# A change to a kernel

A Trainium2 kernel in raw Bass. Each change is traced through the code before it is run; then its result is given, and at the end why.

## The inputs

The reference program's inputs, by name, type and shape:

~~~text
L0_attn_hidden_states: float32 [2, 1024, 256]
L0_attn_Wq: float32 [256, 256]
L0_attn_Wk: float32 [256, 256]
L0_attn_Wv: float32 [256, 256]
L0_attn_Wo: float32 [256, 256]
L0_attn_splat_positions: float32 [16, 8, 16]
L0_attn_splat_directions: float32 [16, 8, 16]
L0_attn_splat_log_scales: float32 [16, 8]
L0_attn_splat_log_amplitudes: float32 [16, 8]
L0_attn_directional_strength: float32 []
L0_attn_position_sensitivity: float32 []
L0_attn_gsa_strength: float32 []
L0_ffn_gate_w: float32 [256, 768]
L0_ffn_up_w: float32 [256, 768]
L0_ffn_down_w: float32 [768, 256]
L0_ffn_gate_scale: float32 [768]
L0_ffn_up_scale: float32 [768]
L0_ffn_down_scale: float32 [256]
L1_attn_memory: float32 [256, 128]
L1_attn_Wq: float32 [1024, 256]
L1_attn_Wk: float32 [1024, 128]
L1_attn_Wv: float32 [1024, 128]
L1_attn_Wo: float32 [256, 1024]
L1_attn_log_beta: float32 [8]
L1_attn_g_state: float32 [256]
L1_attn_b_state: float32 [256]
L1_attn_g_mem: float32 [128]
L1_attn_b_mem: float32 [128]
L1_ffn_ln1_w: float32 [256]
L1_ffn_ln2_w: float32 [256]
L1_ffn_kv_d_w: float32 [256, 64]
L1_ffn_q_d_w: float32 [256, 64]
L1_ffn_k_u_w: float32 [64, 128]
L1_ffn_v_u_w: float32 [64, 256]
L1_ffn_q_u_w: float32 [64, 128]
L1_ffn_rope_k_w: float32 [256, 128]
L1_ffn_rope_q_w: float32 [64, 128]
L1_ffn_o_w: float32 [256, 256]
L1_ffn_sh_gate: float32 [256, 128]
L1_ffn_sh_up: float32 [256, 128]
L1_ffn_sh_down: float32 [128, 256]
L1_ffn_r_gate: float32 [7, 256, 128]
L1_ffn_r_up: float32 [7, 256, 128]
L1_ffn_r_down: float32 [7, 128, 256]
L1_ffn_router_w: float32 [256, 7]
L1_ffn_router_b: float32 [7]
~~~

## The kernel

This version passes the check below. Parts that the changes do not touch are left out, as marked.

~~~python
from collections import deque
from contextlib import ExitStack, contextmanager
from itertools import islice
import numpy as np
import concourse.bass as bass
from concourse import mybir
F32 = mybir.dt.float32
F32R = mybir.dt.float32r
BF16 = mybir.dt.bfloat16
U32 = mybir.dt.uint32
ALU = mybir.AluOpType
ACT = mybir.ActivationFunctionType
X_AXIS = mybir.AxisListType.X
P = 128
B, S, D = 2, 1024, 256
# ... lines 16 to 23 left out
HH, NM = 8, 256
MC = NM // P
NE, NR = 8, 7
EPS = 1e-5
# ... lines 28 to 34 stand in the diff
    def __init__(self, nc, ctx, ins, out):
        self.nc, self.ctx, self.ins, self.out = nc, ctx, ins, out
        self.scopes = [ctx]
        self.stages = []
# ... lines 39 to 60 left out
    def ps(self, name, shape, dt=F32):
        self.n += 1
        n = int(np.prod(shape[1:]))
        t = self.scopes[-1].enter_context(self.nc.psum_tensor(f"{name}_{self.n}", [P, -(-n // 512) * 512], dt))
        dims = "abcd"[:len(shape) - 1]
        return t[:, 0:n].rearrange(f"p ({' '.join(dims)}) -> p {' '.join(dims)}",
                                   **dict(zip(dims, shape[1:]))) if len(dims) > 1 else t[:, 0:n]
# ... lines 68 to 92 left out
def products(e, out, pairs):
    last = None
    for n, (lhsT, rhs) in enumerate(pairs):
        last = e.matmul(out, lhsT, rhs, start=n == 0, stop=n == len(pairs) - 1)
# ... lines 97 to 99 left out
class Constants(Stage):
    def __init__(self, k):
        self.k = k
        k.ident = k.sb("ident", [P, P])
# ... lines 104 to 106 left out
        self.made = k.sem("constants")
    def pool(self, e):
        k, step = self.k, Steps(self.made)
# ... lines 110 to 113 left out
        e.wait_ge(self.made, step.n)
        def keep(t, compare, base, pattern, by_row, fill):
            step(e.affine_select(out=t, in_=t, compare_op=compare, fill=fill, base=base, pattern=pattern,
                                 channel_multiplier=by_row))
            e.wait_ge(self.made, step.n)
        keep(k.ident[:], ALU.not_equal, 0, [[-1, P]], 1, 1.0)
        for half in (0, HALF):
# ... lines 121 to 127 left out
        for half in (0, HALF):
            keep(k.mask_by[:, 1], ALU.not_equal, half + HALF - 1, [[0, 2], [0, HALF]], -1, BIG)
class Moments:
# ... lines 131 to 133 left out
        self.mean, self.var, self.half = k.sb("mean", [P, n]), k.sb("var", [P, n]), k.sb("half", [P, n])
# ... lines 135 to 137 left out
    def finish(self, e, step, done, count=1):
        st, mean, var, half = self.st, self.mean, self.var, self.half
        e.wait_ge(step.sem, step.n)
        step(e.tensor_tensor(mean[:], st[:, :, 1], st[:, :, 4], ALU.add))
        step(e.tensor_tensor(half[:], st[:, :, 1], st[:, :, 4], ALU.subtract))
        step(e.tensor_tensor(var[:], st[:, :, 2], st[:, :, 5], ALU.add))
        e.wait_ge(step.sem, step.n)
        step(e.tensor_scalar(mean[:], mean[:], 0.5, None, ALU.mult))
        step(e.tensor_tensor(half[:], half[:], half[:], ALU.mult))
        e.wait_ge(step.sem, step.n)
        step(e.tensor_scalar(half[:], half[:], 0.25, None, ALU.mult))
        e.wait_ge(step.sem, step.n)
        e.scalar_tensor_tensor(var[:], var[:], 1.0 / self.d, half[:], ALU.mult, ALU.add).then_inc(done, 1)
        e.wait_ge(done, count)
def half_root(k, e, var):
    return e.activation(var[:], var[:], ACT.Sqrt, bias=k.eps[:])
class FirstNorm(Stage):
# ... lines 155 to 160 left out
            self.xn = [k.sb("xn", [P, D]) for _ in range(2)]
            self.pt = [k.ps("pt", [P, DC, P]) for _ in range(2)]
# ... lines 163 to 180 left out
    def pe(self, e):
        k = self.k
        e.wait_ge(self.wvl_made, 1)
        for t in range(NT + 1):
            p = t % 2
            if t < NT:
# ... lines 187 to 189 left out
                for c in range(DC):
                    turn = e.transpose(self.pt[p][:, c, :], self.xn[p][:, c * P:(c + 1) * P], k.ident[:])
# ... lines 192 to 217 left out
        k, step = self.k, Steps(self.steps)
# ... lines 219 to 249 left out
        self.pos, self.dirs, self.half = (k.sb(n, [P, DC, P]) for n in ("pos", "dirs", "half"))
# ... lines 251 to 352 left out
        b, step = self.b, Steps(self.b_steps)
# ... lines 354 to 364 left out
        q, step = self.cols, Steps(self.steps)
# ... lines 366 to 429 left out
        self.gs, self.us, self.dsc = k.sb("gs", [P, FC]), k.sb("us", [P, FC]), k.sb("dsc", [P, D])
# ... lines 431 to 438 left out
        for _ in islice(self.left, count):
            pass
    def operations(self, e):
        unit, step = self.unit, Steps(self.steps)
# ... lines 443 to 468 left out
class SwiGLU(Stage):
# ... lines 470 to 476 left out
            self.py = [k.ps("py", [P, D]) for _ in range(2)]
# ... lines 478 to 483 left out
    def pe(self, e):
        w = self.w
        e.wait_ge(w.scales_loaded, 48)
        for i in range(NB + 1):
            x = slice(i * 512, i * 512 + 512)
            for f in range(FC):
# ... lines 490 to 499 left out
                if i and 1 <= f <= 4:
# ... lines 501 to 505 left out
                    products(e, self.py[n % 2][:], [(part[self.slot(i - 1, g)][:, ts], w.dw[:, g, :]) for g in range(FC)
                                                    for part in (self.fh, self.fl)]).then_inc(self.down_in, 1)
# ... lines 508 to 511 left out
    def act(self, e):
        w = self.w
        for m in range(NB * FC + 1):
            if m < NB * FC:
# ... lines 516 to 519 left out
                e.activation(self.sg[b][:], self.pg[b][:], ACT.Silu, scale=w.gs[:, f:f + 1]).then_inc(self.silu_made, 1)
# ... lines 521 to 525 left out
    def dve(self, e):
        k, w = self.k, self.w
        for m in range(NB * FC + 1):
# ... lines 529 to 537 left out
            if m:
# ... lines 539 to 541 left out
                e.tensor_tensor(self.fl[(m - 1) % self.SLOTS][:], self.fz[(m - 1) % 3][:],
                                f32(self.fh[(m - 1) % self.SLOTS][:]), ALU.subtract).then_inc(self.fl_made, 1)
# ... lines 544 to 554 left out
    def pool(self, e):
        k = self.k
        for n in range(NT):
# ... lines 558 to 560 left out
            e.tensor_tensor(k.x[:, n, :], k.x[:, n, :], self.y[n % 2][:], ALU.add).then_inc(self.added, 1)
# ... lines 562 to 565 left out
        for part in self.parts:
            part.pe(e)
    def act(self, e):
        for part in self.parts:
            part.act(e)
    def dve(self, e):
        for part in self.parts:
            part.dve(e)
    def pool(self, e):
        for part in self.parts:
            part.pool(e)
    def sp(self, e):
        for part in self.parts:
# ... lines 579 to 582 left out
class AttentionOperands:
    def __init__(self, k, kinds, scope, early):
        self.early = early
# ... lines 586 to 592 left out
        self.qs = [k.sb_right(scope, "queries", [P, 2, S], F32R) for _ in range(early)]
# ... lines 594 to 596 left out
        for _ in range(self.early, 3):
# ... lines 598 to 606 left out
    def load(self, k, e, g):
        p = g % 3
        for w, (_, tile, at, first) in enumerate(self.of):
            u, q, keys = self.head(g, w), self.qs[p][:, tile, :], self.ks[p][:, tile, :]
            for t, r, src, n in ((q, 0, k.rec_q, 32), (q, 32, k.rec_q, 16), (keys, 0, k.rec_k, 16), (keys, 16, k.rec_k, 32)):
                e.dma_start(f32(t[at + r:at + r + n, :]), src[u, first:first + n, :]).then_inc(self.loaded[p], 16)
class AttentionStart(Stage):
    def __init__(self, k, t, records):
        self.k, self.t, self.records = k, t, records
        self.made = k.sem("made")
    def clear(self, e):
# ... lines 618 to 629 stand in the diff
        operands.others(k)
        self.negmax = [k.sb("negmax", [P, 2, 4, QT]) for _ in range(2)]
        self.rows = [k.sb("rows", [4 * QT, P], F32R) for _ in range(2)]
        self.probs = [k.sb("probs", [P, 4, block_width(*block)]) for block in BLOCKS]
        self.weighed = [k.sb("weighed", [P, 512]) for _ in range(2)]
        self.rec = [k.sb("rec", [P, 4, 4]) for _ in range(2)]
        self.tmp = [k.sb("tmp", [P, 4, 4, HD]) for _ in range(2 if operands.nk == 2 else 0)]
        self.px = [k.ps("px", [P, 2, 512]) for _ in range(2)]
# ... lines 638 to 644 stand in the diff
        self.k, self.ops, self.t, self.records = k, operands, t, records
        self.order = self.ORDERS[operands.nk]
        self.vals, self.heads = k.vals, k.heads
# ... lines 648 to 650 left out
        self.place_made = k.sem("place_made")
# ... lines 652 to 667 left out
        return max(n for n, (_, block) in enumerate(self.steps) if block == i)
# ... lines 669 to 673 left out
    def schedule(self):
# ... lines 675 to 678 left out
        for g in range(groups):
            ahead = self.maxima(g + 1) if g + 1 < groups else iter(())
            values += [(g, i) for i in range(n)]
            scores, halves = iter(self.steps), {"d": [(g - 1, 1), (g, 0)], "t": [(g - 1, 1), (g, 0)]}
            for later in range(g + 2 if g else self.ops.early, min(g + 3, groups)):
                yield "load", later, None, None
            for what in self.order if g else self.first():
# ... lines 686 to 695 left out
                elif what in "dt":
                    of, half = halves[what].pop(0)
                    if of >= 0:
                        yield "drain" if what == "d" else "turn", of, None, half
# ... lines 700 to 702 left out
        yield "drain", groups - 1, None, 1
        yield "turn", groups - 1, None, 1
    def first(self):
        order = self.order
        for _ in range(order[:order.index("d")].count("v")):
# ... lines 708 to 710 left out
        out, scores, late = "", 0, 0
        for what in order:
# ... lines 713 to 715 left out
            if what == "r":
                out += "m" * late
                late = 0
            out += what
            if what == "s":
                scores += 1
                if scores >= 16 and late:
                    out += "m"
                    late -= 1
        return out
    def width(self, i):
        half, j = self.blocks[i]
        return block_width(half, j), j >= 4 * half
    def sp(self, e):
        k, tl, t = self.k, self.ops, self.t
# ... lines 731 to 737 stand in the diff
                    self.records.wait_stored(e)
                tl.load(k, e, g)
            elif what == "rows":
                e.wait_ge(self.x_read, self.places(g, "rows", None))
                rows = f32(tl.qs[g % 3][STACK:STACK + HALF + 1:HALF, :, :]).rearrange("r w (t q) -> r (w t) q", t=QT)
                e.dma_start(rows, f32(t.rows[g % 2][:])).then_inc(self.row_sent, 16)
        for p in range(3):
            e.wait_ge(self.loaded[p], 16 * tl.PARTS * len(range(p, tl.groups, 3)))
        e.wait_ge(self.row_sent, 16 * tl.groups)
    def places(self, g, what, arg):
        at = self.units.index((what, g, None, arg))
# ... lines 749 to 755 stand in the diff
            if what in ("max", "rows", "turn"):
                places += 1
            if what == "max":
                width, parts = arg
                diag = [t * P + P == c + width for t, c in parts][0]
                if g > maxed:
                    e.wait_ge(self.loaded[p], 16 * ops.PARTS * (g // 3 + 1))
                    maxed = g
# ... lines 764 to 769 stand in the diff
                            at = HALF * n
                            to = px[:, n, 0:len(parts) * width].rearrange("p (s k) -> p s k", k=width)
                            e.matmul(to[:, :, width - P + HALF * side:width - HALF + HALF * side],
                                     k.mask_of[at:at + HALF, side, :], k.mask_by[at:at + HALF, side, 0:len(parts), :],
                                     start=side == 0, stop=False, skip_group_check=True)
                for s, (t, c) in enumerate(parts):
                    for n in range(2):
                        _, tile, at, _ = ops.of[w + n]
                        x = e.matmul(px[:, n, s * width:(s + 1) * width], ops.qs[p][at:at + STACK, tile, t * P:(t + 1) * P],
                                     ops.ks[p][at:at + STACK, tile, c:c + width], start=fresh and not diag, stop=True,
                                     skip_group_check=True)
                x.then_inc(self.x_in, 1)
            elif what == "rows":
                e.wait_ge(self.max_whole, g + 1)
                e.wait_ge(self.x_read, places - 1)
                e.matmul(px[0:4 * QT, 0, 0:P], tl.negmax[g % 2][:, 0].rearrange("p w t -> p (w t)"), k.ident[:],
                         start=True, stop=True).then_inc(self.x_in, 1)
            elif what == "scores":
                _, tile, at, _ = ops.of[w]
# ... lines 789 to 793 left out
                if scores >= 3:
                    e.wait_ge(self.exp_made, scores - 2)
                fresh = not ops.adds(w)
                e.matmul(tl.pss[scores % 3][:, 512 - width:512], ops.ks[p][at:at + STACK + 1, tile, j * P:(j + 1) * P],
                         ops.qs[p][at:at + STACK + 1, tile, q1 - width:q1], start=fresh, stop=True,
                         skip_group_check=not fresh).then_inc(self.scored, 1)
                scores += 1
            elif what == "values":
                half, j = self.blocks[arg]
                width, diag = self.width(arg)
                e.wait_ge(self.exp_made, 48 * g + self.last_step(arg) + 1)
                if diag:
                    e.wait_ge(self.cut, self.cuts(g, arg))
# ... lines 807 to 813 left out
            elif what == "turn":
                e.wait_ge(self.po_read, 2 * g + arg + 1)
                e.wait_ge(self.x_read, places - 2)
# ... lines 817 to 821 left out
    def act(self, e):
        tl, n = self.t, len(self.blocks)
        scores = 0
        for what, g, w, arg in self.units:
            if what == "scores":
                width, _ = self.width(arg)
                e.wait_ge(self.scored, scores + 1)
                if g:
                    e.wait_ge(self.summed, n * (g - 1) + arg + 1)
# ... lines 831 to 833 left out
            elif what == "drain":
                e.wait_ge(self.summed, n * g + 4 * (2 * arg + 1))
                if g:
                    e.wait_ge(self.x_in, self.places(g - 1, "turn", arg))
                e.activation(tl.weighed[arg][:], tl.po[:], ACT.Copy).then_inc(self.po_read, 1)
    def dve(self, e):
        tl = self.t
        places, turns, rec, most_steps = 0, 0, Steps(self.rec_steps), Steps(self.max_steps)
        for what, g, w, arg in self.units:
# ... lines 843 to 845 left out
            if what == "max":
# ... lines 847 to 849 left out
                e.wait_ge(self.x_in, places)
# ... lines 851 to 858 left out
            elif what == "rows":
                most = tl.negmax[g % 2]
                e.wait_ge(self.x_read, places - 1)
                least = e.tensor_tensor(most[:, 0, :, 4:QT], most[:, 0, :, 4:QT], most[:, 1, :, 0:4], ALU.min)
                if self.ops.nk == 2:
                    most_steps(least)
                    e.wait_ge(self.max_steps, most_steps.n)
                    e.tensor_tensor(most[:, 0, 3::-2, :], most[:, 0, 3::-2, :], most[:, 0, 0:3:2, :],
                                    ALU.subtract).then_inc(self.max_whole, 1)
                else:
                    least.then_inc(self.max_whole, 1)
                e.wait_ge(self.x_in, places)
                if g >= 2:
                    e.wait_ge(self.row_sent, 16 * (g - 1))
                e.tensor_copy(tl.rows[g % 2][:], px[0:4 * QT, 0, 0:P]).then_inc(self.x_read, 1)
            elif what == "turn":
                e.wait_ge(self.x_in, places)
# ... lines 876 to 878 left out
                part = tl.rec[turns % 2]
                rec(e.reciprocal(part[:], ov[:, :, :, HD]))
                e.wait_ge(self.rec_steps, rec.n)
                if self.ops.nk == 2:
                    rec(e.tensor_tensor(part[:], part[:], self.k.blend[:], ALU.mult))
                    e.wait_ge(self.rec_steps, rec.n)
                    out = tl.tmp[turns % 2][:]
                else:
                    if turns == 0:
                        self.records.wait_stored(e)
                    out = self.heads[:, 4 * g:4 * g + 4, 4 * arg:4 * arg + 4, :].rearrange("p w t d -> p t w d")
                e.tensor_tensor(out, ov[:, :, :, 0:HD], part[:].unsqueeze(3).to_broadcast([P, 4, 4, HD]),
                                ALU.mult).then_inc(self.x_read, 1)
                turns += 1
    def pool(self, e):
# ... lines 894 to 899 stand in the diff
            if what == "scores":
                width, diag = self.width(arg)
                if diag and steps % 48 == self.last_step(arg):
                    block = tl.probs[arg][:, :, 0:P]
# ... lines 904 to 907 left out
            elif what == "turn":
                if self.ops.nk == 2:
                    e.wait_ge(self.x_read, self.places(g, "turn", arg))
                    tmp = tl.tmp[turns % 2]
                    out = self.heads[:, 2 * g:2 * g + 2, 4 * arg:4 * arg + 4, :].rearrange("p w t d -> p t w d")
                    e.tensor_tensor(out, tmp[:, :, 0:2, :], tmp[:, :, 2:4, :], ALU.add).then_inc(self.head_out, 1)
                turns += 1
class OutputAndMemory(Stage):
# ... lines 916 to 932 left out
                self.py = [k.ps("py", [P, 2, D]) for _ in range(3)]
# ... lines 934 to 947 left out
    def pe(self, e):
        k = self.k
        def turn(t):
            e.wait_ge(self.o_made, t + 1)
            if t >= 3:
                e.wait_ge(self.added, t - 2)
            for c in range(DC):
                x = e.transpose(self.py[t % 3][:, 0, c * P:(c + 1) * P], self.o[t % 4][:, c * P:(c + 1) * P], k.ident[:])
            x.then_inc(self.turned, 1)
# ... lines 957 to 964 left out
        for t in range(NT):
# ... lines 966 to 968 left out
            products(e, self.py[t % 3][:, 1], [(self.ot[t % 4][:, c, :], self.w[:, c, :])
                                               for c in range(DC)]).then_inc(self.y_in, 1)
# ... lines 971 to 992 left out
    def act(self, e):
        k = self.k
        for t in range(NT):
# ... lines 996 to 1001 left out
            if t >= 4:
                e.wait_ge(self.y_in, t - 3)
# ... lines 1004 to 1024 left out
    def dve(self, e):
        k = self.k
        mem, of_x, of_h = Steps(self.mem_steps), Steps(self.x_steps), Steps(self.h_steps)
        for t in range(NT):
# ... lines 1029 to 1032 left out
            if t == 14:
# ... lines 1034 to 1038 left out
                for m in range(MC):
                    e.tensor_scalar(self.mn[:, m, :], self.mem[:, m, :], self.mm.mean[:, m:m + 1], self.mm.var[:, m:m + 1],
                                    ALU.subtract, ALU.mult).then_inc(self.mem_normed, 1)
            e.wait_ge(self.y_in, t + 1)
            e.tensor_tensor(k.x[:, t, :], k.x[:, t, :], self.py[t % 3][:, 1], ALU.add).then_inc(self.added, 1)
# ... lines 1044 to 1047 left out
        e.tensor_scalar(self.mt[:], self.pa[0][0][:, 0], self.gm[:], self.bm[:], ALU.mult, ALU.add).then_inc(self.mt_made, 1)
# ... lines 1049 to 1061 left out
        for h in range(HH):
            for t in (2 * h, 2 * h + 1):
                e.tensor_scalar(k.h[:, t, :], k.x[:, t, :], self.mx.mean[:, t:t + 1], self.mx.var[:, t:t + 1],
                                ALU.subtract, ALU.mult).then_inc(self.h_made, 1)
            e.wait_ge(self.folded, h + 1)
            e.tensor_copy(k.to_out[:, h], self.pa[h % 2][2][:]).then_inc(self.c_out, 1)
# ... lines 1068 to 1077 left out
        e.tensor_tensor(k.rms[:], mean[:], var[:], ALU.add).then_inc(self.h_squares, 1)
        for n, root in enumerate((k.hop_scale, k.rms)):
            e.wait_ge(self.h_roots, n + 1)
            of_h(e.reciprocal(root[:], root[:]))
    def pool(self, e):
        for t in range(NT):
            if t >= 4:
                e.wait_ge(self.turned, t - 3)
            e.tensor_copy(self.o[t % 4][:].rearrange("p (h d) -> p h d", h=H),
# ... lines 1087 to 1093 stand in the diff
        self.n = self.CHAINS * self.GROUPS * self.STEPS
        chains = range(self.CHAINS)
        with k.scope():
            self.gs, self.bs = k.sb("gs", [P, DC]), k.sb("bs", [P, DC])
            self.carry, self.share, self.spread = k.sb("carry", [P, 128]), k.sb("share", [P, 8]), k.sb("spread", [P, 8])
            self.xn = [k.sb("xn", [P, D]) for _ in range(2)]
            self.xt = [k.sb("xt", [P, 2, DC, P]) for _ in chains]
            self.sw = [k.sb("sw", [P, 2, HH, NM]) for _ in range(self.CHAINS + 1)]
            self.ra, self.rp = [k.sb("ra", [P, NM, 2]) for _ in range(7)], [k.sb("rp", [P, NM, 2]) for _ in range(6)]
            self.top = [k.sb("top", [P, 16, 8]) for _ in chains]
            self.sums = k.sb("sums", [P, 16, 8])
            self.st = [[k.sb("st", [P, self.PAIRS, 6]) for _ in range(2)] for _ in chains]
            self.z = [[k.sb("z", [P, 16]) for _ in range(2)] for _ in chains]
            self.neg, self.tau, self.m2, self.root, self.rec, self.step, self.inv, self.w, self.y = (
                [k.sb(n, [P, 16]) for _ in chains] for n in "neg tau m2 root rec step inv w y".split())
            self.pss = [k.ps("pss", [P, 4, NM]) for _ in range(2)]
            self.pt = [k.ps("pt", [P, 4, P]) for _ in range(2)]
            self.pz = [k.ps("pz", [P, D]) for _ in range(2)]
        (self.loaded, self.consts, self.tau_made, self.xn_made, self.state_in, self.xt_made, self.scored, self.s_made, self.top_made,
         self.ra_made, self.rp_made, self.ra_read, self.rp_read, self.cut_made, self.turned, self.wt_made,
         self.y_in, self.y_out, self.math) = k.sems(
            "loaded consts tau_made xn_made state_in xt_made scored s_made top_made ra_made rp_made ra_read rp_read cut_made "
            "turned wt_made y_in y_out math")
        self.neg_made, self.asked, self.root_made = ([k.sem(n) for _ in chains] for n in "neg_made asked root_made".split())
        self.move_made = [k.sem("move_made") for _ in chains]
        self.summed, self.spread_made, self.pool_steps = k.sems("summed spread_made pool_steps")
    def tile(self, g, i):
        return 2 * (g % 4 + 4 * (g // 12)) + i
    def rounds(self, beat):
        return [(beat - 1 - r, r) for r in (2, 1, 0) if 0 <= beat - 1 - r < self.n]
    def ends(self, g):
        return 0 <= g < self.n and g // 4 % 3 == 2
    def begins(self, g):
# ... lines 1127 to 1132 stand in the diff
        return self.sw[g % 5][:, i, h, c * P:(c + 1) * P]
    def sp(self, e):
        e.dma_start(self.gs[:], self.k.ins["g_state"]).then_inc(self.loaded, 16)
        e.dma_start(self.bs[:], self.k.ins["b_state"]).then_inc(self.loaded, 16)
        e.wait_ge(self.loaded, 32)
    def pe(self, e):
        e.drain()
        k = self.k
        def turn(g, q):
            n = 8 * g + q
# ... lines 1143 to 1148 stand in the diff
            x.then_inc(self.turned, 1)
        def scores(g, i, half):
            n, step = 4 * g + 2 * i + half, g // 4 % 3
            if n >= 2:
                e.wait_ge(self.s_made, n - 1)
            if step:
                e.wait_ge(self.wt_made, 8 * (g - 4) + 4 * i + 2 * half + 2)
            else:
                e.wait_ge(self.xt_made, 2 * (g % 4 + 4 * (g // 12)) + i + 1)
            rhs = k.again if step else k.to_scores
            for h in range(4):
                for c in range(2):
# ... lines 1161 to 1206 stand in the diff
        def relus(g, r, q, n):
            c = g % 4
            e.wait_ge(self.neg_made[c], 4 * (g // 4) + r + 1)
# ... lines 1210 to 1215 left out
        def root(g, r):
            c = g % 4
            e.wait_ge(self.asked[c], 3 * (g // 4) + r + 1)
            e.activation(self.root[c][:], self.z[c][0][:] if r == 0 else self.y[c][:], ACT.Sqrt).then_inc(self.root_made[c], 1)
        def square(g, q):
            n = 8 * g + q
            e.wait_ge(self.turned, n + 1)
            e.activation(self.view(g, q).rearrange("p h n -> p (h n)"), self.pt[n % 2][:].rearrange("p a t -> p (a t)"),
                         ACT.Square).then_inc(self.wt_made, 1)
        def scores(g, i, half):
            n = 4 * g + 2 * i + half
            e.wait_ge(self.scored, n + 1)
            if self.ends(g - 5):
                e.wait_ge(self.y_in, self.tile(g - 5, i) + 1)
# ... lines 1230 to 1237 left out
        for beat in self.beats():
            rounds = {r: g for g, r in self.rounds(beat)}
            last = {r: g for g, r in self.rounds(beat - 1)}
# ... lines 1241 to 1247 left out
            if w is not None:
                scores(w, 0, 0)
            for q in range(self.BY_ACT):
                if 1 in rounds:
                    relus(rounds[1], 1, q, ra)
                    ra += 1
            if w is not None:
                scores(w, 0, 1)
            for q in range(self.BY_ACT):
# ... lines 1257 to 1264 stand in the diff
                if 2 in rounds and q < self.PAIRS:
                    cut(rounds[2], q)
                if 2 in rounds and q >= 2:
                    square(rounds[2], q - 2)
                if q == 4:
                    if w is not None:
                        scores(w, 1, 1)
                    if 1 in rounds:
                        root(rounds[1], 1)
    def pool(self, e):
# ... lines 1275 to 1283 left out
        def state(g):
            for i in range(2):
# ... lines 1286 to 1288 left out
                e.tensor_scalar(self.xn[n % 2][:], k.h[:, n, :], k.hop_mean[:, n:n + 1], k.hop_scale[:, n:n + 1],
                                ALU.subtract, ALU.mult).then_inc(self.xn_made, 1)
        def most(g, r):
# ... lines 1292 to 1294 left out
            e.tensor_scalar(self.tau[c][:], self.neg[c][:], -1.0, 0.0, ALU.mult, ALU.add).then_inc(self.tau_made, 1)
# ... lines 1296 to 1308 left out
        def spread(g):
# ... lines 1310 to 1313 left out
            e.tensor_tensor(self.sums[:], self.sums[:], self.spread[:].unsqueeze(1).to_broadcast([P, 16, 8]),
                            ALU.add).then_inc(self.spread_made, 1)
        state(0)
        for beat in self.beats():
            rounds = {r: g for g, r in self.rounds(beat)}
# ... lines 1319 to 1327 left out
    def start(self, e, g):
        e.wait_ge(self.top_made, 16 * (g + 1))
        e.tensor_tensor_scan(self.sums[:].rearrange("p h n -> p (h n)"), self.carry[:],
                             self.top[g % 4][:].rearrange("p h n -> p (h n)"), 0.0, ALU.mult,
                             ALU.add).then_inc(self.summed, 1)
# ... lines 1333 to 1335 left out
    def newton(self, e, g, r, step, read_a, read_p):
# ... lines 1337 to 1340 left out
        neg, m2, root, rec, move, inv, w, y = (t[c][:] for t in (
# ... lines 1342 to 1344 left out
        by_pool = m[:, 2 * self.BY_ACT:]
        step(e.tensor_tensor(by_pool, by_pool, neg[:, 2 * self.BY_ACT:], ALU.add))
        at = step.n
        yield
        e.wait_ge(self.math, at)
        step(e.tensor_tensor(m2, m, m, ALU.mult))
        at = step.n
        yield
        e.wait_ge(self.math, at)
# ... lines 1354 to 1366 stand in the diff
            at = step.n
            step(e.scalar_tensor_tensor(w, m, 2.0, m_old, ALU.mult, ALU.add))
            e.wait_ge(self.move_made[c], 2 * (g // 4) + r)
            step(e.reciprocal(inv, move))
            at_inv = step.n
            yield
            e.wait_ge(self.math, at)
            step(e.tensor_tensor(y, z_old, z, ALU.subtract))
            at = step.n
            yield
            e.wait_ge(self.math, at)
            e.wait_ge(self.math, at_inv)
            step(e.tensor_tensor(y, y, inv, ALU.mult))
            at = step.n
            yield
            e.wait_ge(self.math, at)
            step(e.scalar_tensor_tensor(y, w, -2.0 / 3.0, y, ALU.mult, ALU.add))
            at = step.n
            yield
            e.wait_ge(self.math, at)
            step(e.scalar_tensor_tensor(y, z, -1.0, y, ALU.add, ALU.mult))
            at = step.n
            yield
            e.wait_ge(self.math, at)
            step(e.tensor_tensor(y, y, inv, ALU.mult))
            at = step.n
            yield
            e.wait_ge(self.math, at)
            step(e.scalar_tensor_tensor(y, y, -3.0, m2, ALU.mult, ALU.add))
            at = step.n
            yield
            e.wait_ge(self.math, at)
            e.tensor_scalar(y, y, 0.0, None, ALU.max).then_inc(self.asked[c], 1)
            yield
            e.wait_ge(self.root_made[c], 3 * (g // 4) + r + 1)
            step(e.tensor_tensor(rec, root, m, ALU.add))
            at = step.n
            yield
            e.wait_ge(self.math, at)
            step(e.reciprocal(rec, rec))
            at = step.n
            yield
            e.wait_ge(self.math, at)
            step(e.scalar_tensor_tensor(move, z, -1.0, rec, ALU.add, ALU.mult))
        at = step.n
        yield
        e.wait_ge(self.math, at)
        x = e.scalar_tensor_tensor(neg, move, -1.0 / NM, neg, ALU.mult, ALU.add)
        x.then_inc(self.neg_made[c], 1)
    def dve(self, e):
        e.drain()
        k = self.k
        step = Steps(self.math)
        self.bn_a, self.bn_p = 0, 0
        e.wait_ge(self.loaded, 32)
        e.wait_ge(self.consts, 18)
        def finish(ops):
            for _ in ops:
                pass
        def moments(g, r, between):
            st = self.st[g % 4][r % 2]
            pool, act = range(self.BY_ACT, self.PAIRS), range(self.BY_ACT)
            for q in [*pool, *act] if r == 2 else [*act, *pool]:
                if q < self.BY_ACT:
                    e.wait_ge(self.ra_made, self.bn_a + 1)
                    e.bn_stats(st[:, q, :], self.ra[self.bn_a % 7][:].rearrange("p n h -> p (n h)")).then_inc(self.ra_read, 1)
                    self.bn_a += 1
                else:
                    e.wait_ge(self.rp_made, self.bn_p + 1)
# ... lines 1436 to 1455 stand in the diff
            n = self.tile(g, i)
            e.wait_ge(self.y_in, n + 1)
            e.tensor_tensor(k.x[:, n, :], k.x[:, n, :], self.pz[i][:], ALU.add).then_inc(self.y_out, 1)
        for i in range(2):
            state(0, i)
        late = iter(())
        for beat in self.beats():
            rounds = {r: g for g, r in self.rounds(beat)}
            w = beat if beat < self.n else None
# ... lines 1465 to 1495 stand in the diff
    PARTS = ((0, 0), (1, 0), (0, 1), (1, 1))
    stores_go_on = True
    def __init__(self, k, operands, place):
# ... lines 1499 to 1508 left out
            self.xn = [k.sb("xn", [P, D]) for _ in range(8)]
# ... lines 1510 to 1512 left out
            self.pt = [k.ps("pt", [P, DC, P]) for _ in range(2)]
# ... lines 1514 to 1524 left out
        self.th, self.tl = parts[:4], parts[4:]
    def sp(self, e):
        k, ops = self.k, self.operands
        e.dma_start(self.ln1[:], k.ins["ln1_w"]).then_inc(self.ln_loaded, 16)
        for n, src, _ in self.names:
# ... lines 1530 to 1532 left out
        for i in range(NB):
            for n, (s, c) in enumerate(self.PARTS):
                scratch, h0 = (k.rec_q, k.rec_k)[s], (i // 2) * H + c * 8
                e.wait_ge(self.tl_made, 4 * i + n + 1)
                for r, t in ((0, self.th), (HD, self.tl)):
                    e.dma_start(scratch[h0:h0 + 8, r:r + HD, (i % 2) * 512:(i % 2) * 512 + 512],
                                f32(t[n])).then_inc(self.sent[n], 16)
# ... lines 1540 to 1546 stand in the diff
            e.wait_ge(self.sent[n], 32 * NB)
    def pe(self, e):
        k, hi, lo = self.k, self.hi, self.lo
        def turn(t):
            if t % 8 < 4 and t < 4:
                e.wait_ge(self.xn_by_dve, t + 1)
            else:
                e.wait_ge(self.xn_by_act, t - 3)
            if t >= 2:
                e.wait_ge(self.xl_made, DC * (t - 1))
            for c in range(DC):
                x = e.transpose(self.pt[t % 2][:, c, :], self.xn[t % 8][:, c * P:(c + 1) * P], k.ident[:])
            x.then_inc(self.turned, 1)
# ... lines 1560 to 1570 left out
        def part(i, n):
# ... lines 1572 to 1612 left out
    def act(self, e):
# ... lines 1614 to 1622 left out
        def norm(t):
            if t >= 8:
                e.wait_ge(self.turned, t - 7)
            e.activation(self.xn[t % 8][:], k.h[:, t, :], ACT.Copy, scale=k.rms[:, t:t + 1]).then_inc(self.xn_by_act, 1)
# ... lines 1627 to 1637 left out
        def part(i, n):
# ... lines 1639 to 1651 left out
        for n, _, _ in self.names[1:]:
# ... lines 1653 to 1677 left out
    def dve(self, e):
        k = self.k
        def low(t):
            i, ts = t // 4, slice(t % 4 * P, (t % 4 + 1) * P)
            e.wait_ge(self.xh_made, DC * (t + 1))
            for c in range(DC):
                e.scalar_tensor_tensor(self.xl[i % 2][:, c, ts], self.pt[t % 2][:, c, :], self.ln1[:, c:c + 1],
                                       f32(self.xh[i % 2][:, c, ts]), ALU.mult, ALU.subtract).then_inc(self.xl_made, 1)
        def latents(i):
            e.wait_ge(self.dh_made, i + 1)
            e.tensor_tensor(self.dl[i % 2][:], self.pd[:], f32(self.dh[i % 2][:]), ALU.subtract).then_inc(self.dl_made, 1)
# ... lines 1689 to 1697 left out
        def rest(i, n):
            m = 4 * i + n
            e.wait_ge(self.th_made, m + 1)
            e.scalar_tensor_tensor(self.tl[n], self.ta[m % 2][:], 1.0 if self.PARTS[n][0] else HD ** -0.5,
                                   f32(self.th[n]), ALU.mult, ALU.subtract).then_inc(self.tl_made, 1)
        for t in range(4):
            e.tensor_scalar(self.xn[t][:], k.h[:, t, :], k.rms[:, t:t + 1], None, ALU.mult).then_inc(self.xn_by_dve, 1)
# ... lines 1705 to 1707 left out
        for m, (n, _, _) in enumerate(self.names):
            e.wait_ge(self.hi_made, m + 1)
            e.tensor_tensor(self.lo[n][:], self.raw[n][:], f32(self.hi[n][:]), ALU.subtract).then_inc(self.lo_made, 1)
# ... lines 1711 to 1732 left out
        rest(NB - 1, 3)
    def pool(self, e):
        ops = self.operands
# ... lines 1736 to 1741 stand in the diff
            e.wait_ge(self.tb_made, m + 1)
            e.tensor_tensor(self.ta[m % 2][:], self.ta[m % 2][:], self.tb[m % 2][:], ALU.add).then_inc(self.summed, 1)
class OutputAndExperts(Stage):
    TURN, LOGITS = 9, 11
    def __init__(self, k):
# ... lines 1747 to 1758 left out
            self.xn = [k.sb("xn", [P, D]) for _ in range(8)]
# ... lines 1760 to 1769 left out
                self.pt = [k.ps("pt", [P, DC, P]) for _ in range(2)]
                self.pl = [k.ps("pl", [P, 64]) for _ in range(2)]
            self.pg, self.pu = [k.ps("pg", [P, 512]) for _ in range(2)], [k.ps("pu", [P, 512]) for _ in range(2)]
            self.py = [k.ps("py", [P, D]) for _ in range(4)]
        (self.wo_loaded, self.small_loaded, self.loaded, self.dw_loaded, self.o_made, self.o_turned, self.ot_made,
# ... lines 1775 to 1777 left out
         self.y_in, self.y_read) = k.sems(
# ... lines 1779 to 1791 left out
    def pe(self, e):
        k = self.k
        def turn(t):
            e.wait_ge(self.o_made, t + 1)
            if t >= 4:
                e.wait_ge(self.added, t - 3)
            for c in range(DC):
                x = e.transpose(self.po[t % 4][:, 0, c * P:(c + 1) * P], self.o[t][:, c * P:(c + 1) * P], k.ident[:])
            x.then_inc(self.o_turned, 1)
# ... lines 1801 to 1832 left out
        def down(m):
            i, n, b = m // NE, m % NE, m % 2
            e.wait_ge(self.fused, m + 1)
            for t in range(4):
                if m:
                    e.wait_ge(self.y_read, 4 * (m - 1) + t + 1)
                e.matmul(self.py[t][:], self.hz[b][:, t * P:(t + 1) * P], self.dw[:, n, :], start=True,
                         stop=True).then_inc(self.y_in, 1)
# ... lines 1841 to 1856 left out
    def act(self, e):
        k = self.k
        for u in self.steps_before():
# ... lines 1860 to 1867 left out
            if 0 <= b < NT // 4 and u % 4 == 2:
                e.wait_ge(self.squares, b + 1)
                half_root(k, e, k.rms[:, 4 * b:4 * b + 4]).then_inc(self.root_made, 1)
# ... lines 1871 to 1929 left out
        k, step, stats = self.k, Steps(self.steps), Steps(self.stats)
# ... lines 1931 to 2025 left out
def stages(k):
    first = k.used()
# ... lines 2028 to 2032 left out
    k.h, half = place[:, 0:NT * D].rearrange("p (t d) -> p t d", t=NT), place[:, NT * D:]
    k.hop_mean, k.hop_scale, k.rms = k.sb("hop_mean", [P, NT]), k.sb("hop_scale", [P, NT]), k.sb("rms", [P, NT])
    out = [Constants(k)]
    with ExitStack() as kept:
        with k.scope():
# ... lines 2038 to 2055 left out
            last = OutputAndMemory(k)
# ... lines 2057 to 2071 left out
def two_layer_kernel(nc, ins, out):
    with ExitStack() as ctx:
        k = Kernel(nc, ctx, ins, out)
        todo = stages(k)
# ... lines 2076 to 2187 left out
~~~

## The check

Each version is built for the chip and then run in the instruction-level simulator with its race detector on. The run must end, and the outputs must be finite and agree with the reference within bounds. A version can fail by a data race, a semaphore race, a deadlock, NaN or inf, wrong values, a read of memory that it has not written, or a refusal by the build. The simulator fills memory that was never written with NaN and refuses most reads of bytes that still belong to an earlier tile.

## Change 1, to the kernel above

~~~diff
--- before.py
+++ after.py
@@ -28,7 +28,7 @@
 BIG = -3.0e38
 REC = 64
 HALF = P // 2
-STACK = 48
+STACK = HALF - 1
 def f32(x):
     return x.bitcast(F32)
 class Kernel:
@@ -618,12 +618,13 @@
         t = self.t
         self.records.wait_stored(e)
         for p in range(t.early):
+            e.memset(f32(t.qs[p][:]), 0.0).then_inc(self.made, 1)
             e.memset(f32(t.ks[p][:]), 1.0).then_inc(self.made, 1)
     def sp(self, e):
         t = self.t
         self.records.wait_stored(e)
         for p in range(t.early):
-            e.wait_ge(self.made, p + 1)
+            e.wait_ge(self.made, 2 * (p + 1))
             t.load(self.k, e, p)
 class AttentionTiles:
     def __init__(self, k, operands):
@@ -638,7 +639,7 @@
         self.pss = [k.ps("pss", [P, 512]) for _ in range(3)]
         self.po = k.ps("po", [P, 512])
 class Attention(Stage):
-    ORDERS = {1: "msmssmsvsmsmssvvdsmsmssssmsssmsmssvsmmssvsmssvmssdvsmsmvsssmvssmsmvsmssvsssvrtssstsss", 2: "mmsssmsmmsssvvmssmsssmsssmsdsmssvmsssmvmssvvdmssmsvsmssvssmstsstsmssmssvmsssvvrssvsss"}
+    ORDERS = {1: "mmsssvmssmsvmsssmvsmsssmsssdmssstsmssmvmsssmvsmsvvdssmsmvsssmvmsssmvssmsvsssrtsssvsss", 2: "mmssvmsmssvmssmsvsmsssmsmsssvsmdsssmvsmssmvsmssvsmsvsmssdmsmssvmsssmvsssvrsssttsssvss"}
     CHUNKS = ((P, ((0, 0), (4, 512))), (2 * P, ((1, 0), (5, 512))), (3 * P, ((2, 0),)), (3 * P, ((6, 512),)),
               (512, ((3, 0),)), (512, ((7, 512),)), (512, ((4, 0),)), (512, ((5, 0),)), (512, ((6, 0),)), (512, ((7, 0),)))
     def __init__(self, k, operands, t, records):
@@ -731,7 +732,7 @@
         for what, g, _, _ in self.units:
             if what == "load":
                 if g < 3:
-                    e.wait_ge(self.place_made, g + 1 - tl.early)
+                    e.wait_ge(self.place_made, 2 * (g + 1 - tl.early))
                 else:
                     e.wait_ge(self.scored, 48 * (g - 2))
                 if g == tl.groups // B:
@@ -749,7 +750,7 @@
         return sum(u[0] in ("max", "rows", "turn") for u in self.units[:at + 1])
     def pe(self, e):
         k, tl, ops = self.k, self.t, self.ops
-        places, scores, maxed = 0, 0, -1
+        places, scores, maxed, std_place = 0, 0, -1, {}
         for what, g, w, arg in self.units:
             p = g % 3
             px = tl.px[places % 2]
@@ -764,6 +765,10 @@
                 if places > 2:
                     e.wait_ge(self.x_read, places - 2)
                 fresh = not ops.adds(w)
+                if fresh:
+                    std_place[arg] = places
+                else:
+                    assert places == std_place[arg] + 2
                 if diag and fresh:
                     for side in range(2):
                         for n in range(2):
@@ -894,6 +899,7 @@
         tl, n = self.t, len(self.blocks)
         turns = 0
         for p in range(self.ops.early, 3):
+            e.memset(f32(self.ops.qs[p][:]), 0.0).then_inc(self.place_made, 1)
             e.memset(f32(self.ops.ks[p][:]), 1.0).then_inc(self.place_made, 1)
         steps = 0
         for what, g, w, arg in self.units:
@@ -1087,7 +1093,12 @@
                           self.heads[:, t // QT * H:(t // QT + 1) * H, t % QT, :]).then_inc(self.o_made, 1)
 class Hopfield(Stage):
     CHAINS, GROUPS, STEPS, ROUNDS = 4, 2, 3, 3
-    BY_ACT = 4
+    BY_ACT = 3
+    RESULTS = (((0, 0, 0) + (1,) * 8, (4,) + (1,) * 8, (4,) + (1,) * 8, (4,) + (1,) * 8, (4,) + (1,) * 8, (8,)),
+               ((0,), (16,), (16,), (16, 0, 0) + (2,) * 8))
+    ADDS_EARLY = {12: [(8, 0)], 13: [(8, 1)], 14: [(9, 0), (9, 1)], 15: [(10, 0)], 16: [(10, 1), (11, 0)], 25: [(20, 1)],
+                  26: [(21, 1)]}
+    ADDS_LATE = {16: [(11, 1)], 24: [(20, 0)], 25: [(21, 0)], 26: [(22, 0), (22, 1)], 27: [(23, 0)]}
     PAIRS = 8
     def __init__(self, k):
         self.k = k
@@ -1127,6 +1138,18 @@
         return g < self.n and g // 4 % 3 == 0
     def beats(self):
         return range(self.n + self.CHAINS)
+    def results(self, beat):
+        before, among = [], [[] for _ in range(self.PAIRS + 2)]
+        for last, table in zip((self.n // 2, self.n), self.RESULTS):
+            first = last - self.CHAINS
+            todo = [(g, i, h) for g in range(first, last) for i in range(2) for h in range(HH)]
+            if 0 <= beat - first - 3 < len(table):
+                at = sum(map(sum, table[:beat - first - 3]))
+                counts = table[beat - first - 3]
+                before, at = todo[at:at + counts[0]], at + counts[0]
+                for q, count in enumerate(counts[1:]):
+                    among[q], at = todo[at:at + count], at + count
+        return before, among
     def view(self, g, q):
         return self.sw[g % 5][:, q // 4, 2 * (q % 4):2 * (q % 4) + 2, :]
     def turned_view(self, g, i, h, c):
@@ -1143,6 +1166,8 @@
             e.wait_ge(self.cut_made, n + 1)
             if n >= 2:
                 e.wait_ge(self.wt_made, n - 1)
+            if q < 2 and self.begins(g + 4):
+                e.wait_ge(self.xt_made, self.tile(g + 4, q) + 1)
             for h in range(2):
                 for c in range(2):
                     x = e.transpose(self.pt[n % 2][:, 2 * h + c, :], self.view(g, q)[:, h, c * P:(c + 1) * P], k.ident[:])
@@ -1161,46 +1186,46 @@
                     lhsT = self.turned_view(g - 4, i, 4 * half + h, c) if step else self.xt[g % 4][:, i, c, :]
                     x = e.matmul(self.pss[n % 2][:, h, :], lhsT, rhs[:, 4 * half + h, c, :], start=c == 0, stop=c == 1)
             x.then_inc(self.scored, 1)
-        def result(g, i):
+        def result(g, i, h):
             n = self.tile(g, i)
-            state = max(m for m in range(min(g + 6, self.n)) if self.begins(m))
-            e.wait_ge(self.wt_made, 8 * g + 4 * i + 4)
-            e.wait_ge(self.xt_made, self.tile(state, i) + 1)
-            if n >= 2:
+            e.wait_ge(self.wt_made, 8 * g + 4 * i + h // 2 + 1)
+            if h == 0 and n >= 2:
                 e.wait_ge(self.y_out, n - 1)
-            for h in range(HH):
-                for c in range(2):
-                    x = e.matmul(self.pz[i][:], self.turned_view(g, i, h, c), k.to_out[:, h, c, :],
-                                 start=(h, c) == (0, 0), stop=(h, c) == (HH - 1, 1))
-            x.then_inc(self.y_in, 1)
+            for c in range(2):
+                x = e.matmul(self.pz[i][:], self.turned_view(g, i, h, c), k.to_out[:, h, c, :],
+                             start=(h, c) == (0, 0), stop=(h, c) == (HH - 1, 1))
+            if h == HH - 1:
+                x.then_inc(self.y_in, 1)
         def state(g, i):
             n = self.tile(g, i)
             e.wait_ge(self.xn_made, n + 1)
             if n >= 2:
                 e.wait_ge(self.xt_made, n - 1)
-            if self.ends(g - 6):
-                e.wait_ge(self.y_out, self.tile(g - 6, i) + 1)
+            if g >= 4:
+                e.wait_ge(self.wt_made, 8 * (g - 4))
             for c in range(DC):
-                x = e.transpose(self.pz[i][:, c * P:(c + 1) * P], self.xn[n % 2][:, c * P:(c + 1) * P], k.ident[:])
+                x = e.transpose(self.pt[i][:, c, :], self.xn[n % 2][:, c * P:(c + 1) * P], k.ident[:])
             x.then_inc(self.state_in, 1)
         for i in range(2):
             state(0, i)
         for beat in self.beats():
+            before, among = self.results(beat)
             if beat < self.n:
                 scores(beat, 0, 0)
                 scores(beat, 0, 1)
             if self.begins(beat + 1):
                 for i in range(2):
                     state(beat + 1, i)
+            for part in before:
+                result(*part)
             if beat < self.n:
                 scores(beat, 1, 0)
                 scores(beat, 1, 1)
-            for i in range(2):
-                if self.ends(beat - 4):
-                    result(beat - 4, i)
-                if 0 <= beat - 3 < self.n:
-                    for q in range(4 * i, 4 * i + 4):
-                        turn(beat - 3, q)
+            for q in range(self.PAIRS + 2):
+                if q < self.PAIRS and 0 <= beat - 3 < self.n:
+                    turn(beat - 3, q)
+                for part in among[q]:
+                    result(*part)
     def act(self, e):
         e.drain()
         ra = 0
@@ -1257,8 +1282,8 @@
                 if 0 in rounds:
                     relus(rounds[0], 0, q, ra)
                     ra += 1
-            if 2 in rounds:
-                root(rounds[2], 2)
+                if q == 1 and 2 in rounds:
+                    root(rounds[2], 2)
             if w is not None:
                 scores(w, 1, 0)
             for q in range(self.PAIRS + 2):
@@ -1354,13 +1379,15 @@
         x = e.scalar_tensor_tensor(z, m2, 256.0, st[:, :, 2], ALU.mult, ALU.add)
         if r == 0:
             x.then_inc(self.asked[c], 1)
+            yield
             step(e.reciprocal(rec, m))
+            for _ in range(8):
+                yield
+            e.wait_ge(self.root_made[c], 3 * (g // 4) + 1)
+            step(e.tensor_tensor(root, z, root, ALU.subtract))
             at = step.n
             yield
-            e.wait_ge(self.root_made[c], 3 * (g // 4) + 1)
-            step(e.tensor_tensor(root, z, root, ALU.subtract))
-            yield
-            e.wait_ge(self.math, step.n)
+            e.wait_ge(self.math, at)
             step(e.tensor_tensor(move, root, rec, ALU.mult))
         else:
             step(x)
@@ -1436,20 +1463,21 @@
                     e.bn_stats(st[:, q, :], self.rp[self.bn_p % 6][:].rearrange("p n h -> p (n h)")).then_inc(self.rp_read, 1)
                     self.bn_p += 1
                 next(between, None)
-                next(between, None)
-            finish(between)
-        def largest(g, i, half):
+                if g + r + 1 >= self.n:
+                    next(between, None)
+        def largest(g, i, half, between):
             n = 4 * g + 2 * i + half
             e.wait_ge(self.s_made, n + 1)
             for h in range(4 * half, 4 * half + 4):
                 e.max(self.top[g % 4][:, 8 * i + h, :], self.sw[g % 5][:, i, h, :]).then_inc(self.top_made, 1)
+                next(between, None)
         def state(g, i):
             n = self.tile(g, i)
             e.wait_ge(self.state_in, n + 1)
             if g >= 12:
                 e.wait_ge(self.scored, 4 * (g - 11))
             for c in range(DC):
-                x = e.tensor_scalar(self.xt[g % 4][:, i, c, :], self.pz[i][:, c * P:(c + 1) * P], self.gs[:, c:c + 1],
+                x = e.tensor_scalar(self.xt[g % 4][:, i, c, :], self.pt[i][:, c, :], self.gs[:, c:c + 1],
                                     self.bs[:, c:c + 1], ALU.mult, ALU.add)
             x.then_inc(self.xt_made, 1)
         def result(g, i):
@@ -1465,31 +1493,31 @@
             if 2 in rounds:
                 moments(rounds[2], 2, late)
             finish(late)
+            after = self.newton(e, rounds[2], 2, step, self.bn_a, self.bn_p) if 2 in rounds else iter(())
             if 1 <= beat <= self.n:
                 self.least(e, beat - 1)
-            if self.ends(beat - 5):
-                result(beat - 5, 1)
+            for tile in self.ADDS_EARLY.get(beat, ()):
+                result(*tile)
             if w is not None:
-                largest(w, 0, 0)
-            after = self.newton(e, rounds[2], 2, step, self.bn_a, self.bn_p) if 2 in rounds else iter(())
+                largest(w, 0, 0, after)
             if 1 in rounds:
                 moments(rounds[1], 1, after)
             finish(after)
+            after = self.newton(e, rounds[1], 1, step, self.bn_a, self.bn_p) if 1 in rounds else iter(())
             if self.begins(beat + 1):
                 for i in range(2):
                     state(beat + 1, i)
             if w is not None:
-                largest(w, 0, 1)
-            after = self.newton(e, rounds[1], 1, step, self.bn_a, self.bn_p) if 1 in rounds else iter(())
+                largest(w, 0, 1, after)
             if 0 in rounds:
                 moments(rounds[0], 0, after)
             finish(after)
-            if self.ends(beat - 4):
-                result(beat - 4, 0)
+            for tile in self.ADDS_LATE.get(beat, ()):
+                result(*tile)
             late = self.newton(e, rounds[0], 0, step, self.bn_a, self.bn_p) if 0 in rounds else iter(())
             if w is not None:
-                largest(w, 1, 0)
-                largest(w, 1, 1)
+                largest(w, 1, 0, late)
+                largest(w, 1, 1, late)
                 self.start(e, w)
         result(self.n - 1, 1)
 class LatentProjections(Stage):
@@ -1540,7 +1568,7 @@
             if i == 2:
                 for n in range(4):
                     e.wait_ge(self.sent[n], 64)
-                e.wait_ge(self.cleared, 1)
+                e.wait_ge(self.cleared, 2)
                 ops.load(k, e, 0)
     def wait_stored(self, e):
         for n in range(4):
@@ -1736,6 +1764,7 @@
         e.memset(self.vals[:], 0.0).then_inc(self.vals_clear, 1)
         e.wait_ge(self.vals_clear, 1)
         e.memset(self.vals[:, :, :, HD:HD + 1], 1.0).then_inc(self.vals_clear, 1)
+        e.memset(f32(ops.qs[0][:]), 0.0).then_inc(self.cleared, 1)
         e.memset(f32(ops.ks[0][:]), 1.0).then_inc(self.cleared, 1)
         for m in range(4 * NB):
             e.wait_ge(self.ta_made, m + 1)
~~~

### Trace

1. The diff, hunk by hunk:
 - `STACK` goes 48 → 63.
 - `AttentionStart` gains a memset of `qs[p]`, and its wait becomes `2 * (p + 1)`.
 - Both `ORDERS` strings change.
 - The `place_made` wait is doubled.
 - PE gains `std_place` and an assert.
 - Attention's pool gains memsets of `qs`.
 - Hopfield: `BY_ACT` 4 → 3, tables `RESULTS`, `ADDS_EARLY`, `ADDS_LATE`, and a `results(beat)` method.
 - `turn` gains an `xt_made` wait. `result` is split per head. `state` moves from `pz[i]` to `pt[i]`.
 - ACT's `root(…, 2)` moves to `q == 1`. `newton`'s yields move. `moments` and `largest` interleave differently.
 - `cleared` wait goes 1 → 2, with a `qs[0]` memset.

2. Rows with `STACK` = 63. The loads fill 48 rows from `at` (0 or 64). The max matmul reads rows at..at+62. Are rows 48..62 written? q is memset to 0.0 and k to 1.0 before the loads, so they add 0. The `rows` DMA addresses `[63:128:64]`, rows 63 and 127, in bounds. Scores read 64 rows, and row 63 is maxima times 1.0. Later loads touch only the 48 rows, so the zeros remain. A stale row 63 is outside the max read.

3. Counts. Start: two increments per p, wait 2(p+1). Attention: g = early waits 2, the next 4. Latent: qs then ks give 2. Each wait covers both memsets. Can the new `qs` memset hit `th`/`tl` while stores go on? The passing `Attention` loads for g = 1 already wrote `qs` without `wait_stored`, which in `Attention` stands only at `g == tl.groups // B` and before `heads` is written. The allocation lines are left out.

4. `ORDERS[2]`: m before r counts 20. v is 4 before the first d, 4 between, 4 after, so 12. s is 48. Old: 12 v and 48 s. `ORDERS[1]`: m 20, v 3+4+5 = 12, s 47. The old string for key 1 also counts 47 s, 20 m and 12 v, so the left-out schedule lines handle the same number. Drain of half 0 needs 4 values of g: exactly four v stand between the d's in both.

5. Can the assert fire? It needs a non-fresh max two places after its fresh one. For nk = 2 all 20 m precede r and both t, and d takes no place, so max places are consecutive. The order in `maxima` is left out; a fresh, fresh, add, add order satisfies it over 5 quads. The old string had t's after the 17th m, which that assert would refuse; there the max is only a softmax shift. For nk = 1 a t falls after 9 m, harmless if every max is fresh.

6. `results` totals. Table 0, beats 11..16: 8, 12, 12, 12, 12, 8 = 64. Table 1, beats 23..26: 0, 16, 16, 32 = 64. Each is 4 groups × 2 × 8 heads. `among` has 10 slots and the longest tuple has 10 after the first.

7. First trip, beat 11: `(8,0,h)` at q = h+2 waits `wt_made` 65 + h//2. Square(8, h//2) needs turn h//2, issued earlier. Beat 12: (8,1,0..3) before, (8,1,4..7) at q 0..3, (9,0,0..3) at q 4..7. The last block waits `y_out` 1, from `ADDS_EARLY[12]`, whose `y_in` 1 came in beat 11. Beat 13: (9,1,0) waits `y_out` 2, from the early add of (8,1). Beat 14: (10,0,0) waits 3; the early list adds (9,0) and (9,1). Beat 15: (11,0) waits 5, given by (10,0). Beat 16: (11,1) waits 6, given by (10,1); late adds (11,1). No cycle.

8. Last trips. Beat 24: tiles 8 and 9 wait 7 and 8; eight adds are done. Beat 25: tiles 10, 11 wait 9 (late 24) and 10 (early 25). Beat 26: tile 12 waits 11 (late 25), tile 13 waits 12 (early 26). Tile 14 at q = 2 waits `y_out` 13, from the late list of beat 26. Does that DVE add need a turn that PE holds back? Only round 2 exists there, and its newton needs `root`, which ACT issues before the cuts and squares. The add proceeds. Tile 15 at q = 6 waits 14, also late 26. Sixteen adds in tile order, ending with `result(self.n - 1, 1)`.

9. Overwriting `sw`: ACT `scores(g)` waits `y_in` of g-5. At g = 15, i = 1 it needs `y_in` 6, from beat 15's `before`, issued ahead of `scores(15,1,·)`. At g = 16, i = 1 it needs 8, whose result needs `y_out` 6 from DVE's early list, which needs nothing of `scores(16,1)`. Closed.

10. `state` in `pt[i]`. At beat 11, state(12) waits `wt_made` 64: every square through group 7 has read `pt`. Its own predecessor is covered by `xt_made` n-1. Afterwards turn(8,0) and turn(8,1) write `pt[0]`, `pt[1]` after `xt_made` 9 and 10. For groups 0..3 the first turn is at beat 3, after `scores(3,1,·)`, which waited for `xt_made` 8. `pz` now holds results only, each tile guarded by `y_out` n-1. The removed `xt_made` and `y_out` waits guarded the old sharing. Both are PSUM tiles of one bank, legal for PE transposes and DVE reads.

11. `BY_ACT` = 3 and root 2. ACT's ring index in a beat: r2 0..2, r1 3..5, r0 6..8, over 7 tiles. Root 2 follows index 7, which needs only index 0 read; `moments(…, 2)` did that before newton 2 starts. The loop runs q = 1 whether or not round 0 exists. Pool makes five per round over 6 tiles; its index 9 needs index 3 read, also in `moments` 2. Its exact waits are left out.

12. `newton` r = 0: `rec`'s reciprocal steps first, and `at` is taken after the later subtract, so the wait for `at` covers both. `z` is covered through `asked` and `root_made`. Every generator is exhausted by `finish(late)` or `finish(after)` before its successor. `largest` writes `top[g % 4]` and newton another chain's tiles.

13. Weighing: no fault followed to an end. The riskiest new access is the state transpose into `pt`, closed by `e.wait_ge(self.wt_made, 8 * (g - 4))` and the `xt_made` wait in `turn`. The residue is left-out schedule and allocation lines. The forecast is a pass.

Verdict before the run: it passes the check (chance of passing: 80 in 100).

### Result

The version passed the check. It also gave the right result on a Trainium2 chip.

## Why change 1 passed

A near version failed with a data race:

~~~text
PsumBankConflict: PSUM bank conflict (core 0): PE WRITE(pz_387) and the earlier DVE READ(pz_387) both use PSUM bank 6, partitions 0-31, and nothing orders them: the earlier instruction is DVE instruction #1629 and engine PE is only synchronized with DVE instructions through #1627.
[cut]
~~~

From that version to this one:

~~~diff
--- before.py
+++ after.py
@@ -1120,5 +1120,5 @@
             self.pss = [k.ps("pss", [P, 4, NM]) for _ in range(2)]
             self.pt = [k.ps("pt", [P, 4, P]) for _ in range(2)]
-            self.pz = [k.ps("pz", [P, 2, D]) for _ in range(2)]
+            self.pz = [k.ps("pz", [P, D]) for _ in range(2)]
         (self.loaded, self.consts, self.tau_made, self.xn_made, self.state_in, self.xt_made, self.scored, self.s_made, self.top_made,
          self.ra_made, self.rp_made, self.ra_read, self.rp_read, self.cut_made, self.turned, self.wt_made,
@@ -1167,4 +1167,6 @@
             if n >= 2:
                 e.wait_ge(self.wt_made, n - 1)
+            if q < 2 and self.begins(g + 4):
+                e.wait_ge(self.xt_made, self.tile(g + 4, q) + 1)
             for h in range(2):
                 for c in range(2):
@@ -1191,5 +1193,5 @@
                 e.wait_ge(self.y_out, n - 1)
             for c in range(2):
-                x = e.matmul(self.pz[i][:, 1, :], self.turned_view(g, i, h, c), k.to_out[:, h, c, :],
+                x = e.matmul(self.pz[i][:], self.turned_view(g, i, h, c), k.to_out[:, h, c, :],
                              start=(h, c) == (0, 0), stop=(h, c) == (HH - 1, 1))
             if h == HH - 1:
@@ -1200,6 +1202,8 @@
             if n >= 2:
                 e.wait_ge(self.xt_made, n - 1)
+            if g >= 4:
+                e.wait_ge(self.wt_made, 8 * (g - 4))
             for c in range(DC):
-                x = e.transpose(self.pz[i][:, 0, c * P:(c + 1) * P], self.xn[n % 2][:, c * P:(c + 1) * P], k.ident[:])
+                x = e.transpose(self.pt[i][:, c, :], self.xn[n % 2][:, c * P:(c + 1) * P], k.ident[:])
             x.then_inc(self.state_in, 1)
         for i in range(2):
@@ -1474,5 +1478,5 @@
                 e.wait_ge(self.scored, 4 * (g - 11))
             for c in range(DC):
-                x = e.tensor_scalar(self.xt[g % 4][:, i, c, :], self.pz[i][:, 0, c * P:(c + 1) * P], self.gs[:, c:c + 1],
+                x = e.tensor_scalar(self.xt[g % 4][:, i, c, :], self.pt[i][:, c, :], self.gs[:, c:c + 1],
                                     self.bs[:, c:c + 1], ALU.mult, ALU.add)
             x.then_inc(self.xt_made, 1)
@@ -1480,5 +1484,5 @@
             n = self.tile(g, i)
             e.wait_ge(self.y_in, n + 1)
-            e.tensor_tensor(k.x[:, n, :], k.x[:, n, :], self.pz[i][:, 1, :], ALU.add).then_inc(self.y_out, 1)
+            e.tensor_tensor(k.x[:, n, :], k.x[:, n, :], self.pz[i][:], ALU.add).then_inc(self.y_out, 1)
         for i in range(2):
             state(0, i)
~~~

The most fragile place is the PSUM slot through which PE hands the Hopfield state to DVE.

In the near version, `pz` was `[P, 2, D]`, or 512 fp32 values. The PSUM skill page makes that one 2 KiB bank. The state transposes used half 0 and the results used half 1. The page says that two engines in one bank and quadrant need an order, even on disjoint columns. The message names the bank and the partitions of both accesses, not their columns.

The near `result` waited for `wt_made` and `y_out`, neither of which follows DVE's state read. The near `state` waited for `xt_made`, which does not follow DVE's result read. The message reports a PE write of `pz_387` against DVE read #1629, with PE ordered only through #1627. It does not say which half either access used. Likely pairs are a result matmul beside the read in DVE's `state`, or a state transpose beside the read in DVE's `result`.

This version gives `pz` to results alone, and `if h == 0 and n >= 2: e.wait_ge(self.y_out, n - 1)` orders its reuse. The state moves to `pt[i]`. There `e.wait_ge(self.wt_made, 8 * (g - 4))` lets ACT finish the earlier squares: 64 at g = 12. Then `e.wait_ge(self.xt_made, self.tile(g + 4, q) + 1)` holds `turn(8, 0)` and `turn(8, 1)` for 9 and 10.

The trace in hindsight. The forecast was right. Step 10 decided it: it names both waits on `pt` and leaves `pz` to results.

Step 4 is false where it says of `ORDERS[1]` "s 47" and "The old string for key 1 also counts 47 s". Both strings hold 48 s, with 20 m and 12 v, which agrees with the 48 per group in the waits.

The allocation in step 3, the order of `maxima` in step 5 and the Pool ring waits in step 11 rested on left-out lines. The pass settles for this build that the assert does not fire and that the checker finds no race in those places. The chip result is reported separately and was right.

To carry over. When PSUM traffic is moved or two uses share a tile, list for each bank every engine's reads and writes, disjoint columns included, and find the wait that orders each cross-engine pair in both directions.
